# A change to a kernel

A Trainium2 kernel in Tile. Each change is traced through the code before it is run; then its result is given, and at the end why.

## The inputs

From the reference program:

~~~python
kernel_name = 'mk_hybrid_d1_jaxref_r8_52f1ac'
~~~

The reference program's inputs, by name, type and shape:

~~~text
L0_attn_a_x: float32 [1, 2048, 256]
L0_attn_a_Wq: float32 [256, 256]
L0_attn_a_bq: float32 [256]
L0_attn_a_Wk: float32 [64, 256]
L0_attn_a_bk: float32 [64]
L0_attn_a_Wv: float32 [64, 256]
L0_attn_a_bv: float32 [64]
L0_attn_a_Wo: float32 [256, 256]
L0_attn_a_bo: float32 [256]
L0_attn_b_Wq: float32 [256, 256]
L0_attn_b_Wk: float32 [256, 256]
L0_attn_b_Wv: float32 [256, 256]
L0_attn_b_Wo: float32 [256, 256]
L0_ffn_gate_W_packed: int32 [2048, 128]
L0_ffn_gate_scales: float32 [2048, 8]
L0_ffn_up_W_packed: int32 [2048, 128]
L0_ffn_up_scales: float32 [2048, 8]
L0_ffn_down_W_packed: int32 [256, 1024]
L0_ffn_down_scales: float32 [256, 64]
~~~

## The kernel

This version passes the check below. Lines that stand in the diff are not repeated here, as marked.

~~~python
from contextlib import ExitStack
import concourse.bass as bass
import concourse.tile as tile
from concourse import mybir
from concourse._compat import with_exitstack
from concourse.masks import make_identity
F32 = mybir.dt.float32
U8 = mybir.dt.uint8
U32 = mybir.dt.uint32
I32 = mybir.dt.int32
FP8 = mybir.dt.float8e4
AF = mybir.ActivationFunctionType
ALU = mybir.AluOpType
AX = mybir.AxisListType
PSUM = bass.MemoryType.PSUM
P = 128
S = 2048
D = 256
NH = 16
HD = 16
NKV = 4
NG = NH // 4
MLP = 2048
NFC = MLP // P
TB = 512
NB = S // TB
NT = TB // P
EPS = 1e-5
NEG = -3.0e38
QK_SCALE = HD ** -0.5
GELU_A = 0.044715
# ... lines 32 to 48 stand in the diff
    tc: tile.TileContext,
    x: bass.AP,
    wq_a: bass.AP,
    wk_a: bass.AP,
    wv_a: bass.AP,
    wo_a: bass.AP,
    bq: bass.AP,
    bk: bass.AP,
    bv: bass.AP,
    bo: bass.AP,
    wq_b: bass.AP,
    wk_b: bass.AP,
    wv_b: bass.AP,
    wo_b: bass.AP,
    gate_p: bass.AP,
    gate_s: bass.AP,
    up_p: bass.AP,
    up_s: bass.AP,
    down_p: bass.AP,
    down_s: bass.AP,
    rope_cos: bass.AP,
    rope_sin: bass.AP,
    out: bass.AP,
# ... lines 72 to 80 stand in the diff
        return psum.tile([P, 512], F32, tag="m", name="ps_m")
    xt = []
    for b in range(NB):
        xb = const.tile([P, NT, D], F32, tag=f"x{b}", name=f"x{b}")
        nc.sync.dma_start(
# ... lines 86 to 103 stand in the diff
        nc.scalar.dma_start(out=bqkv[:, at : at + n], in_=src.broadcast_to([P, n]))
    cos_t = const.tile([P, S // P, HD], F32, tag="cos", name="cos_t")
# ... lines 106 to 150 stand in the diff
        return xn
    def dequant_steps(pool):
        def unpack(src, scale, lo, hi):
            q = pool.tile([P, TB], I32, tag="dq_q", name="dq_q")
            nc.sync.dma_start(out=q, in_=src) if len(src.shape) == 2 else nc.sync.dma_start(
                out=q.rearrange("p (c h) -> p c h", h=D), in_=src
            )
            s = pool.tile([P, TB], F32, tag="dq_s", name="dq_s")
            for r in range(8):
                rows = s[16 * r : 16 * (r + 1), :]
                row = scale(r)
                if len(row.shape) == 3:
                    rows = rows.rearrange("p (c h) -> p c h", h=D)
                nc.gpsimd.dma_start(out=rows, in_=row.broadcast_to(list(rows.shape)))
            b8 = pool.tile([P, TB], U8, tag="dq_b", name="dq_b")
            nc.gpsimd.tensor_copy(b8, q.bitcast(U8).rearrange("p (n k) -> p n k", k=4)[:, :, 0])
            w = b8.bitcast(U32)
            n = TB // 4
            mag, sgn = 0x1C1C1C1C, 0x80808080
            t = pool.tile([P, n], U32, tag="dq_t", name="dq_t")
            v = pool.tile([P, n], U32, tag="dq_v", name="dq_v")
            nc.vector.tensor_scalar(t, w, 2, mag, ALU.logical_shift_left, ALU.bitwise_and)
            nc.vector.tensor_scalar(v, w, 4, sgn, ALU.logical_shift_left, ALU.bitwise_and)
            el = pool.tile([P, n], U32, tag="dq_l", name="dq_l")
            nc.vector.tensor_tensor(el, t, v, ALU.bitwise_or)
            t2 = pool.tile([P, n], U32, tag="dq_t2", name="dq_t2")
            v2 = pool.tile([P, n], U32, tag="dq_v2", name="dq_v2")
            nc.vector.tensor_scalar(t2, w, 2, mag, ALU.logical_shift_right, ALU.bitwise_and)
            nc.vector.tensor_scalar(v2, w, sgn, None, ALU.bitwise_and)
            eh = pool.tile([P, n], U32, tag="dq_h", name="dq_h")
            nc.vector.tensor_tensor(eh, t2, v2, ALU.bitwise_or)
            for bits, to in ((el, lo), (eh, hi)):
                code, sc = bits.bitcast(FP8), s
                if len(to.shape) == 3:
                    code = code.rearrange("p (c h) -> p c h", h=D)
                    sc = sc.rearrange("p (c h) -> p c h", h=D)
                nc.vector.scalar_tensor_tensor(to, code, 64.0, sc, ALU.mult, ALU.mult)
        steps = []
        for k in range(MLP // TB):
            cols = slice(k * TB, (k + 1) * TB)
            for src, sc, w in ((gate_p, gate_s, wg), (up_p, up_s, wu)):
                steps.append(
                    lambda src=src, sc=sc, w=w, cols=cols: unpack(
                        src[:, cols], lambda r: sc[r : r + 1, cols], w[:, 0, cols], w[:, 1, cols]
                    )
                )
        d_p = down_p.rearrange("(c p) h -> p c h", p=P)
        d_s = down_s.rearrange("(c r) h -> r c h", r=8)
        for k in range(4):
            cc = slice(2 * k, 2 * k + 2)
            w = wd[:, 4 * k : 4 * k + 4, :].rearrange("p (c b) h -> p b c h", b=2)
            steps.append(
                lambda cc=cc, w=w: unpack(
                    d_p[:, cc, :], lambda r: d_s[r : r + 1, cc, :], w[:, 0], w[:, 1]
# ... lines 205 to 523 stand in the diff
    from concourse.bass_utils import run_bass_kernel_spmd
    def weight(name):
        return np.ascontiguousarray(np.asarray(inputs[name]).T)
    def row(name):
        return np.ascontiguousarray(inputs[name]).reshape(1, -1)
    def features(name):
        a = np.asarray(inputs[name]).T
        a = a.reshape(a.shape[0], MLP // 256, P, 2).transpose(0, 1, 3, 2)
        return np.ascontiguousarray(a).reshape(-1, MLP)
    inv_freq = np.float32(1.0) / np.float32(10000.0) ** (
        np.arange(0, HD, 2, dtype=np.float32) / np.float32(HD)
    )
    freqs = np.arange(S, dtype=np.float32)[:, None] * inv_freq[None, :]
    cos = np.repeat(np.cos(freqs), 2, axis=1)
    sin = np.stack((-np.sin(freqs), np.sin(freqs)), axis=-1).reshape(S, HD)
    a, b, f = "L0_attn_a_", "L0_attn_b_", "L0_ffn_"
    arrays = {
        "x": np.ascontiguousarray(inputs[a + "x"]).reshape(S, D),
        "wq_a": weight(a + "Wq"), "wk_a": weight(a + "Wk"), "wv_a": weight(a + "Wv"),
        "wo_a": weight(a + "Wo"),
        "bq": row(a + "bq"), "bk": row(a + "bk"), "bv": row(a + "bv"), "bo": row(a + "bo"),
        "wq_b": weight(b + "Wq"), "wk_b": weight(b + "Wk"), "wv_b": weight(b + "Wv"),
        "wo_b": weight(b + "Wo"),
        "gate_p": features(f + "gate_W_packed"), "gate_s": features(f + "gate_scales"),
        "up_p": features(f + "up_W_packed"), "up_s": features(f + "up_scales"),
        "down_p": weight(f + "down_W_packed"), "down_s": weight(f + "down_scales"),
        "rope_cos": np.ascontiguousarray(cos, dtype=np.float32),
        "rope_sin": np.ascontiguousarray(sin, dtype=np.float32),
    }
    nc = bacc.Bacc("TRN2", target_bir_lowering=False, num_devices=1)
    args = [
        nc.dram_tensor(name, v.shape, mybir.dt.from_np(v.dtype), kind="ExternalInput").ap()
        for name, v in arrays.items()
    ]
    args.append(nc.dram_tensor("out", (S, D), F32, kind="ExternalOutput").ap())
    with tile.TileContext(nc) as tc:
        tile_hybrid_layers(tc, *args)
    r = run_bass_kernel_spmd(nc, [arrays], core_ids=[0])
    return r.results[0]["out"].reshape(1, S, D)
~~~

## The check

Each version is built for the chip and then run in the instruction-level simulator with its race detector on. The run must end, and the outputs must be finite and agree with the reference within bounds. A version can fail by a data race, a semaphore race, a deadlock, NaN or inf, wrong values, a read of memory that it has not written, or a refusal by the build. The simulator fills memory that was never written with NaN and refuses most reads of bytes that still belong to an earlier tile. Tile gives a tile its slot at its first write; tiles of one tag take their slots in the order in which the code first writes them, while other ready work may be reordered; a deadlock over slots is found when the kernel is built. The race detector takes semaphore waits and drains, with what follows from them, as order. Queue order serves between TensorE's matmuls and transposes, except in the row-tile case below; on another engine it does not order a compute instruction's write after an earlier compute instruction's read, whatever the distance. It also counts as data races, when nothing orders them, two engines on one PSUM bank and 32-partition quadrant, reads included; two matmuls from different row tiles of one tiling mode into one bank and quadrant; and two Pool instructions in which different Q7 cores both read or both write the same 16 partitions, the cores being counted from each operand's start partition. A wait on an engine's compute instruction covers its earlier compute instructions. Most reads of SBUF or PSUM bytes last written under another tensor's name are refused, padding included.

## Change 1, to the kernel above

~~~diff
--- before.py
+++ after.py
@@ -32,17 +32,33 @@
 GELU_C = 0.7978845608028654
 VW = HD + 1
 V_PAD = 32 - VW
-def weave(main, side):
-    done = 0
-    for n, step in enumerate(main):
-        step()
-        want = (n + 1) * len(side) // len(main)
-        while done < want:
-            side[done]()
-            done += 1
-    while done < len(side):
-        side[done]()
-        done += 1
+def staged(stages, n):
+    return [
+        lambda f=f, i=at - k: f(i)
+        for at in range(n + len(stages) - 1)
+        for k, f in reversed(list(enumerate(stages)))
+        if 0 <= at - k < n
+    ]
+class Fill:
+    def __init__(self):
+        self.queue = []
+        self.ahead = 0.0
+    def add(self, pieces):
+        self.queue += pieces
+    def spend(self, cost):
+        self.ahead += cost
+        while self.queue and self.ahead >= self.queue[0][0]:
+            piece = self.queue.pop(0)
+            self.ahead -= piece[0]
+            piece[1]()
+        if not self.queue:
+            self.ahead = 0.0
+    def flush(self, upto=None):
+        while self.queue and (upto is None or any(p[2] == upto for p in self.queue)):
+            self.queue.pop(0)[1]()
+        self.ahead = 0.0
+    def left(self):
+        return sum(p[0] for p in self.queue)
 @with_exitstack
 def tile_hybrid_layers(
     ctx: ExitStack,
@@ -72,9 +88,12 @@
 ):
     nc = tc.nc
     const = ctx.enter_context(tc.tile_pool(name="const", bufs=1))
+    wts = ctx.enter_context(tc.tile_pool(name="wts", bufs=1))
     psum = ctx.enter_context(tc.tile_pool(name="psum", bufs=1, space=PSUM))
     def ps_s():
-        return psum.tile([P, 2, 512], F32, tag="s", name="ps_s", bufs=3)
+        return psum.tile([P, 2, 512], F32, tag="s", name="ps_s", bufs=2)
+    def ps_g():
+        return psum.tile([P, 512], F32, tag="g", name="ps_g", bufs=2)
     def ps_av():
         return psum.tile([P, 512], F32, tag="av", name="ps_av")
     def ps_m():
@@ -86,18 +105,18 @@
             out=xb, in_=x[b * TB : (b + 1) * TB, :].rearrange("(t p) d -> p t d", p=P)
         )
         xt.append(xb)
-    def load_w(parts, tag):
+    def load_w(parts, tag, queue):
         width = sum(w.shape[1] for w in parts)
-        t = const.tile([P, 2, width], F32, tag=tag, name=tag)
+        t = wts.tile([P, 2, width], F32, tag=tag, name=tag)
         at = 0
         for w in parts:
             n = w.shape[1]
-            nc.scalar.dma_start(
+            queue.dma_start(
                 out=t[:, :, at : at + n], in_=w.rearrange("(c p) n -> p c n", p=P)
             )
             at += n
         return t
-    wqkv_a = load_w([wq_a, wk_a, wv_a], "wqkv_a")
+    wqkv_a = load_w([wq_a, wk_a, wv_a], "wqkv", nc.scalar)
     bqkv = const.tile([P, D + 2 * 64], F32, tag="bqkv", name="bqkv")
     for src, at in ((bq, 0), (bk, D), (bv, D + 64)):
         n = src.shape[1]
@@ -106,45 +125,57 @@
     sin_t = const.tile([P, S // P, HD], F32, tag="sin", name="sin_t")
     nc.scalar.dma_start(out=cos_t, in_=rope_cos.rearrange("(t p) d -> p t d", p=P))
     nc.scalar.dma_start(out=sin_t, in_=rope_sin.rearrange("(t p) d -> p t d", p=P))
-    wo_a_t = load_w([wo_a], "wo_a")
+    wo_a_t = load_w([wo_a], "wo", nc.scalar)
     bo_t = const.tile([P, D], F32, tag="bo", name="bo_t")
     nc.scalar.dma_start(out=bo_t, in_=bo.broadcast_to([P, D]))
-    wqkv_b = load_w([wq_b, wk_b, wv_b], "wqkv_b")
-    wo_b_t = load_w([wo_b], "wo_b")
+    wqkv_t, wo_ts = {0: wqkv_a}, {0: wo_a_t}
+    def load_second():
+        wqkv_t[1] = load_w([wq_b, wk_b, wv_b], "wqkv", nc.sync)
     ident = const.tile([P, P], F32, tag="ident", name="ident")
     make_identity(nc, ident)
-    mask = const.tile([P, TB], F32, tag="mask", name="mask")
+    mask = const.tile([P, 1, P], F32, tag="mask", name="mask")
     nc.gpsimd.memset(mask, 0.0)
     nc.gpsimd.affine_select(
-        out=mask[:, TB - P :], in_=mask[:, TB - P :], pattern=[[-1, P]],
+        out=mask, in_=mask, pattern=[[0, 1], [-1, P]],
         compare_op=ALU.is_ge, fill=NEG, base=0, channel_multiplier=1,
-    )
-    mask_k = const.tile([P, 2, P], F32, tag="mask_k", name="mask_k")
-    nc.gpsimd.memset(mask_k, 0.0)
-    nc.gpsimd.affine_select(
-        out=mask_k, in_=mask_k, pattern=[[0, 2], [1, P]],
-        compare_op=ALU.is_ge, fill=NEG, base=0, channel_multiplier=-1,
     )
     neg_half = const.tile([P, NT], F32, tag="neg_half", name="neg_half")
     nc.gpsimd.memset(neg_half, -0.5)
     wg = const.tile([P, 2, MLP], F32, tag="wg", name="wg")
     wu = const.tile([P, 2, MLP], F32, tag="wu", name="wu")
     wd = const.tile([P, NFC, D], F32, tag="wd", name="wd")
+    q_pad = const.tile([P, NT, NG, 4, 32], F32, tag="q_pad", name="q_pad")
+    nc.gpsimd.memset(q_pad, 0.0)
+    k_pads = []
+    for n in range(2):
+        k_pad = const.tile([P, NG, 4, 32], F32, tag=f"k_pad{n}", name=f"k_pad{n}")
+        nc.gpsimd.memset(k_pad, 0.0)
+        nc.gpsimd.memset(k_pad[:, :, :, HD : HD + 1], 1.0)
+        k_pads.append(k_pad)
+    vv = []
+    for b in range(NB):
+        v_b = const.tile([P, NT, NH * VW + V_PAD], F32, tag=f"v{b}", name=f"v{b}")
+        nc.gpsimd.memset(v_b, 0.0)
+        ones = v_b[:, :, : NH * VW].rearrange("p t (h c) -> p t h c", c=VW)
+        nc.gpsimd.memset(ones[:, :, :, HD : HD + 1], 1.0)
+        vv.append(v_b)
     small = ctx.enter_context(tc.tile_pool(name="small", bufs=2))
-    def layernorm_stats(xb):
-        stats = small.tile([P, NT, 6], F32, tag="stats", name="stats")
-        mv = small.tile([P, NT, 2], F32, tag="mv", name="mv")
-        for i in range(NT):
+    wk = ctx.enter_context(tc.tile_pool(name="wk", bufs=2))
+    def layernorm_stats(xb, tiles, tag):
+        stats = small.tile([P, NT, 6], F32, tag="stats" + tag, name="stats")
+        mv = small.tile([P, NT, 2], F32, tag="mv" + tag, name="mv")
+        for i in tiles:
             nc.vector.bn_stats(stats[:, i, :], xb[:, i, :])
             nc.vector.bn_aggr(mv[:, i, :], stats[:, i, :])
-        ve = small.tile([P, NT], F32, tag="ve", name="ve")
-        nc.vector.tensor_scalar(ve, mv[:, :, 1], EPS, None, ALU.add)
-        rstd = small.tile([P, NT], F32, tag="rstd", name="rstd")
-        nc.gpsimd.tensor_tensor(rstd, ve, neg_half, ALU.pow)
+        own = slice(tiles[0], tiles[-1] + 1)
+        ve = small.tile([P, NT], F32, tag="ve" + tag, name="ve")
+        nc.vector.tensor_scalar(ve[:, own], mv[:, own, 1], EPS, None, ALU.add)
+        rstd = small.tile([P, NT], F32, tag="rstd" + tag, name="rstd")
+        nc.gpsimd.tensor_tensor(rstd[:, own], ve[:, own], neg_half[:, own], ALU.pow)
         return mv, rstd
-    def normed(xb, i, stats):
+    def normed(xb, i, stats, tag):
         mv, rstd = stats
-        xn = small.tile([P, D], F32, tag="xn", name="xn", bufs=3)
+        xn = small.tile([P, D], F32, tag="xn" + tag, name="xn", bufs=1)
         nc.vector.tensor_scalar(
             xn, xb[:, i, :], mv[:, i, 0:1], rstd[:, i : i + 1], ALU.subtract, ALU.mult
         )
@@ -205,319 +236,363 @@
                 )
             )
         return steps
-    def attention(first, wqkv, wo_t, extra_steps):
-        kvh = NKV if first else NH
-        vw = kvh * VW + V_PAD
-        with ExitStack() as es:
-            kv = es.enter_context(tc.tile_pool(name="kv", bufs=1))
-            wk = es.enter_context(tc.tile_pool(name="wk", bufs=2))
-            extra = extra_steps(wk) if extra_steps else []
-            q_pad = kv.tile([P, NT, NG, 4, 32], F32, tag="q_pad", name="q_pad")
-            nc.gpsimd.memset(q_pad, 0.0)
-            k_pads = []
-            for n in range(2):
-                k_pad = kv.tile([P, NG, 4, 32], F32, tag=f"k_pad{n}", name=f"k_pad{n}")
-                nc.gpsimd.memset(k_pad, 0.0)
-                nc.gpsimd.memset(k_pad[:, :, :, HD : HD + 1], 1.0)
-                k_pads.append(k_pad)
-            kT, vv = [], []
-            for b in range(NB):
-                kT.append(kv.tile([P, NG, TB], F32, tag=f"kT{b}", name=f"kT{b}"))
-                v_b = kv.tile([P, NT, vw], F32, tag=f"v{b}", name=f"v{b}")
-                nc.gpsimd.memset(v_b, 0.0)
-                ones = v_b[:, :, : kvh * VW].rearrange("p t (h c) -> p t h c", c=VW)
-                nc.gpsimd.memset(ones[:, :, :, HD : HD + 1], 1.0)
-                vv.append(v_b)
-            q1T = {}
-            q2T = {}
-            att = {}
-            def prep_steps(b):
-                xb = xt[b]
-                held = {}
-                def begin():
-                    held["stats"] = layernorm_stats(xb)
-                    q1T[b] = wk.tile([P, NG, TB], F32, tag="q1T", name="q1T", bufs=1)
-                def project(i):
-                    xn = normed(xb, i, held["stats"])
-                    if first:
-                        nc.gpsimd.tensor_tensor(xb[:, i, :], xb[:, i, :], bo_t, ALU.add)
-                    pt = ps_m()
-                    for c in range(2):
-                        nc.tensor.transpose(
-                            pt[:, c * P : (c + 1) * P], xn[:, c * P : (c + 1) * P], ident
-                        )
-                    xnT = wk.tile([P, 2, P], F32, tag="xnT", name="xnT")
-                    nc.scalar.copy(xnT, pt[:, : 2 * P].rearrange("p (c t) -> p c t", c=2))
-                    width = wqkv.shape[2]
-                    k_pad = k_pads[i % 2]
-                    v_to = vv[b][:, i, : kvh * VW].rearrange("p (h c) -> p h c", c=VW)[:, :, :HD]
-                    q_to = q_pad[:, i].rearrange("p g j c -> p (g j) c")[:, :, :HD]
-                    if first:
-                        pq = ps_s()[:, 0, :]
-                        for c in range(2):
-                            nc.tensor.matmul(
-                                pq[:, :width], lhsT=xnT[:, c, :], rhs=wqkv[:, c, :],
-                                start=(c == 0), stop=(c == 1),
-                            )
-                        qkv = wk.tile([P, width], F32, tag="qkv", name="qkv")
-                        nc.vector.tensor_tensor(qkv, pq[:, :width], bqkv, ALU.add)
-                        nqk = NH + NKV
-                        qk = qkv[:, : nqk * HD].rearrange("p (h d) -> p h d", d=HD)
-                        t = b * NT + i
-                        cos_b = cos_t[:, t : t + 1, :].broadcast_to([P, nqk, HD])
-                        m1 = wk.tile([P, nqk, HD], F32, tag="m1", name="m1")
-                        nc.gpsimd.tensor_tensor(m1, qk, cos_b, ALU.mult)
-                        m2 = wk.tile([P, nqk, HD], F32, tag="m2", name="m2")
-                        pair = qk.rearrange("p h (f two) -> p h f two", two=2)
-                        m2p = m2.rearrange("p h (f two) -> p h f two", two=2)
-                        sin_p = sin_t[:, t : t + 1, :].rearrange("p h (f two) -> p h f two", two=2)
-                        for to, of in ((0, 1), (1, 0)):
-                            nc.gpsimd.tensor_tensor(
-                                m2p[:, :, :, to], pair[:, :, :, of],
-                                sin_p[:, :, :, to].broadcast_to([P, nqk, HD // 2]), ALU.mult,
-                            )
-                        nc.vector.tensor_tensor(q_to, m1[:, :NH, :], m2[:, :NH, :], ALU.add)
-                        k1, k2 = (
-                            m[:, NH:, :].unsqueeze(2).broadcast_to([P, NKV, 4, HD]) for m in (m1, m2)
-                        )
-                        nc.vector.tensor_tensor(k_pad[:, :, :, :HD], k1, k2, ALU.add)
-                        nc.scalar.copy(
-                            v_to, qkv[:, nqk * HD :].rearrange("p (h d) -> p h d", d=HD)
-                        )
-                    else:
-                        pt = ps_s()
-                        pq, pv = pt[:, 0, :], pt[:, 1, :]
-                        for c in range(2):
-                            nc.tensor.matmul(
-                                pq, lhsT=xnT[:, c, :], rhs=wqkv[:, c, : 2 * D],
-                                start=(c == 0), stop=(c == 1),
-                            )
-                        for c in range(2):
-                            nc.tensor.matmul(
-                                pv[:, :D], lhsT=xnT[:, c, :], rhs=wqkv[:, c, 2 * D :],
-                                start=(c == 0), stop=(c == 1),
-                            )
-                        heads = pq.rearrange("p (h d) -> p h d", d=HD)
-                        nc.vector.tensor_copy(q_to, heads[:, :NH, :])
-                        nc.scalar.copy(
-                            k_pad.rearrange("p g j c -> p (g j) c")[:, :, :HD], heads[:, NH:, :]
-                        )
-                        nc.scalar.copy(v_to, pv[:, :D].rearrange("p (h d) -> p h d", d=HD))
-                def turn(i):
-                    toks = slice(i * P, (i + 1) * P)
-                    for of, to, pt in (
-                        (k_pads[i % 2], kT[b], ps_m()), (q_pad[:, i], q1T[b], ps_s()[:, 0, :])
-                    ):
-                        for g in range(NG):
-                            nc.tensor.transpose(
-                                pt[:, g * P : (g + 1) * P],
-                                of[:, g].rearrange("p j c -> p (j c)"), ident,
-                            )
-                        nc.scalar.copy(to[:, :, toks], pt.rearrange("p (g t) -> p g t", g=NG))
-                steps = [begin]
-                for i in range(NT):
-                    steps += [lambda i=i: project(i), lambda i=i: turn(i)]
-                return steps
-            def max_steps(b, g):
-                held = {}
-                def begin():
-                    held["mx"] = wk.tile([P, NT, 4, NB], F32, tag="mx", name="mx")
-                def scores(i, c):
-                    w = TB if c < b else (i + 1) * P
-                    pts = [ps_s(), ps_s()]
-                    for j in range(4):
-                        rows = slice(32 * j, 32 * j + HD)
-                        nc.tensor.matmul(
-                            pts[j // 2][:, j % 2, :w],
-                            lhsT=q1T[b][rows, g, i * P : (i + 1) * P],
-                            rhs=kT[c][rows, g, :w], start=True, stop=True,
-                        )
-                    to = held["mx"][:, i, :, c]
-                    if c < b:
-                        for pr in range(2):
-                            nc.vector.tensor_reduce(
-                                to[:, 2 * pr : 2 * pr + 2], pts[pr], AX.X, ALU.max
-                            )
-                    else:
-                        for j in range(4):
-                            junk = wk.tile([P, TB], F32, tag="junk", name="junk", bufs=1)
-                            nc.vector.tensor_tensor_reduce(
-                                out=junk[:, :w], in0=pts[j // 2][:, j % 2, :w],
-                                in1=mask[:, TB - w :], scale=1.0, scalar=NEG,
-                                op0=ALU.add, op1=ALU.max, accum_out=to[:, j : j + 1],
-                            )
-                def end():
-                    nc.vector.tensor_reduce(
-                        q_pad[:, :, g, :, HD], held["mx"][:, :, :, : b + 1], AX.X, ALU.max,
-                        negate=True,
-                    )
-                    pt = ps_m()
-                    for i in range(NT):
-                        nc.tensor.transpose(
-                            pt[:, i * P : (i + 1) * P],
-                            q_pad[:, i, g].rearrange("p j c -> p (j c)"), ident,
-                        )
-                    q2T[b, g] = wk.tile([P, TB], F32, tag="q2T", name="q2T")
-                    nc.scalar.copy(q2T[b, g], pt)
-                return (
-                    [begin]
-                    + [lambda i=i, c=c: scores(i, c) for i in range(NT) for c in range(b + 1)]
-                    + [end]
-                )
-            def value_steps(b, g):
-                nk = NT * (b + 1)
-                held = {"pending": None}
-                def begin():
-                    held["av"] = ps_av()
-                def values():
-                    kt, q0, es_ = held["pending"]
-                    for j in range(4):
-                        h = g if first else 4 * g + j
-                        nc.tensor.matmul(
-                            held["av"][32 * j : 32 * j + 32, q0:],
-                            lhsT=vv[kt // NT][:, kt % NT, h * VW : h * VW + 32],
-                            rhs=es_[j // 2][:, j % 2, q0:],
-                            start=(kt == 0), stop=(kt == nk - 1),
-                        )
-                def key_tile(kt):
-                    q0 = max(0, kt - NT * b) * P
-                    es_ = []
-                    pts = [ps_s(), ps_s()]
-                    for j in range(4):
-                        rows = slice(32 * j, 32 * j + HD + 1)
-                        nc.tensor.matmul(
-                            pts[j // 2][:, j % 2, q0:],
-                            lhsT=kT[kt // NT][rows, g, (kt % NT) * P : (kt % NT + 1) * P],
-                            rhs=q2T[b, g][rows, q0:], start=True, stop=True,
-                        )
-                    for pt in pts:
-                        if kt >= NT * b:
-                            nc.vector.tensor_tensor(
-                                pt[:, :, q0 : q0 + P], pt[:, :, q0 : q0 + P], mask_k, ALU.add
-                            )
-                        e = wk.tile([P, 2, TB], F32, tag="e", name="e", bufs=4)
-                        nc.scalar.activation(e[:, :, q0:], pt[:, :, q0:], AF.Exp, scale=QK_SCALE)
-                        es_.append(e)
-                    if held["pending"] is not None:
-                        values()
-                    held["pending"] = (kt, q0, es_)
-                def end():
-                    values()
-                    o = wk.tile([P, TB], F32, tag="o", name="o")
-                    nc.scalar.copy(o, held["av"])
-                    pt = ps_m()
-                    for i in range(NT):
-                        nc.tensor.transpose(
-                            pt[:, i * P : (i + 1) * P], o[:, i * P : (i + 1) * P], ident
-                        )
-                    heads = pt.rearrange("p (t j c) -> p t j c", t=NT, c=32)
-                    rec = wk.tile([P, NT, 4], F32, tag="rec", name="rec")
-                    nc.vector.reciprocal(rec, heads[:, :, :, HD])
-                    if g == 0:
-                        att[b] = wk.tile([P, NT, NG, 4, HD], F32, tag="att", name="att", bufs=1)
+    kT, q1T, q2T, att = {}, {}, {}, {}
+    def qkv_steps(layer, b):
+        first = layer == 0
+        wqkv = wqkv_t[layer]
+        kvh = NH if layer else NKV
+        xb = xt[b]
+        held = {}
+        def begin():
+            held["stats"] = layernorm_stats(xb, range(NT), "a")
+            nc.gpsimd.memset(q_pad[:, :, :, :, HD : HD + 1], 0.0)
+            q1T[layer, b] = wk.tile([P, NG, TB], F32, tag="q1T", name="q1T", bufs=1)
+            kT[layer, b] = wk.tile([P, NG, TB], F32, tag="kT", name="kT", bufs=4)
+        def norm(i):
+            held["xn", i] = normed(xb, i, held["stats"], "a")
+            if first:
+                nc.gpsimd.tensor_tensor(xb[:, i, :], xb[:, i, :], bo_t, ALU.add)
+        def turn_x(i):
+            xn = held["xn", i]
+            pt = ps_m()
+            for c in range(2):
+                nc.tensor.transpose(pt[:, c * P : (c + 1) * P], xn[:, c * P : (c + 1) * P], ident)
+            xnT = wk.tile([P, 2, P], F32, tag="xnT", name="xnT", bufs=1)
+            nc.scalar.copy(xnT, pt[:, : 2 * P].rearrange("p (c t) -> p c t", c=2))
+            held["xnT", i] = xnT
+        def project(i):
+            xnT = held["xnT", i]
+            width = wqkv.shape[2]
+            k_pad = k_pads[i % 2]
+            v_to = vv[b][:, i, : kvh * VW].rearrange("p (h c) -> p h c", c=VW)[:, :, :HD]
+            q_to = q_pad[:, i].rearrange("p g j c -> p (g j) c")[:, :, :HD]
+            if first:
+                pq = ps_s()[:, 0, :]
+                for c in range(2):
+                    nc.tensor.matmul(
+                        pq[:, :width], lhsT=xnT[:, c, :], rhs=wqkv[:, c, :],
+                        start=(c == 0), stop=(c == 1),
+                    )
+                qkv = wk.tile([P, width], F32, tag="qkv", name="qkv", bufs=1)
+                nc.vector.tensor_tensor(qkv, pq[:, :width], bqkv, ALU.add)
+                nqk = NH + NKV
+                qk = qkv[:, : nqk * HD].rearrange("p (h d) -> p h d", d=HD)
+                t = b * NT + i
+                cos_b = cos_t[:, t : t + 1, :].broadcast_to([P, nqk, HD])
+                m1 = wk.tile([P, nqk, HD], F32, tag="m1", name="m1", bufs=1)
+                nc.gpsimd.tensor_tensor(m1, qk, cos_b, ALU.mult)
+                m2 = wk.tile([P, nqk, HD], F32, tag="m2", name="m2", bufs=1)
+                pair = qk.rearrange("p h (f two) -> p h f two", two=2)
+                m2p = m2.rearrange("p h (f two) -> p h f two", two=2)
+                sin_p = sin_t[:, t : t + 1, :].rearrange("p h (f two) -> p h f two", two=2)
+                for to, of in ((0, 1), (1, 0)):
+                    nc.gpsimd.tensor_tensor(
+                        m2p[:, :, :, to], pair[:, :, :, of],
+                        sin_p[:, :, :, to].broadcast_to([P, nqk, HD // 2]), ALU.mult,
+                    )
+                held["m", i] = m1, m2
+                nc.scalar.copy(v_to, qkv[:, nqk * HD :].rearrange("p (h d) -> p h d", d=HD))
+            else:
+                pt = ps_s()
+                pq, pv = pt[:, 0, :], pt[:, 1, :]
+                for c in range(2):
+                    nc.tensor.matmul(
+                        pq, lhsT=xnT[:, c, :], rhs=wqkv[:, c, : 2 * D],
+                        start=(c == 0), stop=(c == 1),
+                    )
+                for c in range(2):
+                    nc.tensor.matmul(
+                        pv[:, :D], lhsT=xnT[:, c, :], rhs=wqkv[:, c, 2 * D :],
+                        start=(c == 0), stop=(c == 1),
+                    )
+                heads = pq.rearrange("p (h d) -> p h d", d=HD)
+                nc.vector.tensor_copy(q_to, heads[:, :NH, :])
+                nc.scalar.copy(
+                    k_pad.rearrange("p g j c -> p (g j) c")[:, :, :HD], heads[:, NH:, :]
+                )
+                nc.scalar.copy(v_to, pv[:, :D].rearrange("p (h d) -> p h d", d=HD))
+        def rotate(i):
+            if first:
+                m1, m2 = held["m", i]
+                q_to = q_pad[:, i].rearrange("p g j c -> p (g j) c")[:, :, :HD]
+                nc.vector.tensor_tensor(q_to, m1[:, :NH, :], m2[:, :NH, :], ALU.add)
+                k1, k2 = (m[:, NH:, :].unsqueeze(2).broadcast_to([P, NKV, 4, HD]) for m in (m1, m2))
+                nc.vector.tensor_tensor(k_pads[i % 2][:, :, :, :HD], k1, k2, ALU.add)
+        def turn(of, to, pt, i):
+            toks = slice(i * P, (i + 1) * P)
+            for g in range(NG):
+                nc.tensor.transpose(
+                    pt[:, g * P : (g + 1) * P], of[:, g].rearrange("p j c -> p (j c)"), ident
+                )
+            nc.scalar.copy(to[:, :, toks], pt.rearrange("p (g t) -> p g t", g=NG))
+        def turn_k(i):
+            turn(k_pads[i % 2], kT[layer, b], ps_m(), i)
+        def turn_q(i):
+            turn(q_pad[:, i], q1T[layer, b], ps_s()[:, 0, :], i)
+        return [begin] + staged([norm, turn_x, project, rotate, turn_k, turn_q], NT)
+    def max_steps(layer, b, g):
+        held = {}
+        def begin():
+            held["mx"] = wk.tile([P, NT, 4, NB], F32, tag="mx", name="mx")
+        def scores(i, c):
+            w = TB if c < b else (i + 1) * P
+            pts = [ps_s(), ps_s()]
+            for j in range(4):
+                rows = slice(32 * j, 32 * j + 32)
+                nc.tensor.matmul(
+                    pts[j // 2][:, j % 2, :w],
+                    lhsT=q1T[layer, b][rows, g, i * P : (i + 1) * P],
+                    rhs=kT[layer, c][rows, g, :w], start=True, stop=True,
+                )
+            to = held["mx"][:, i, :, c]
+            for pr, pt in enumerate(pts):
+                if c == b:
                     nc.vector.tensor_tensor(
-                        att[b][:, :, g], heads[:, :, :, :HD],
-                        rec.unsqueeze(3).broadcast_to([P, NT, 4, HD]), ALU.mult,
-                    )
-                return [begin] + [lambda kt=kt: key_tile(kt) for kt in range(nk)] + [end]
-            def out_steps(b):
-                def project(i):
-                    flat = att[b][:, i].rearrange("p g j c -> p (g j c)")
-                    pt = ps_m()
-                    for c in range(2):
-                        nc.tensor.transpose(
-                            pt[:, c * P : (c + 1) * P], flat[:, c * P : (c + 1) * P], ident
-                        )
-                    aT = wk.tile([P, 2, P], F32, tag="aT", name="aT")
-                    nc.scalar.copy(aT, pt[:, : 2 * P].rearrange("p (c t) -> p c t", c=2))
-                    po = ps_s()[:, 0, :]
-                    for c in range(2):
-                        nc.tensor.matmul(
-                            po[:, :D], lhsT=aT[:, c, :], rhs=wo_t[:, c, :],
-                            start=(c == 0), stop=(c == 1),
-                        )
-                    nc.vector.tensor_tensor(xt[b][:, i, :], po[:, :D], xt[b][:, i, :], ALU.add)
-                return [lambda i=i: project(i) for i in range(NT)]
-            units = [(b, g) for b in range(NB) for g in range(NG)]
-            for step in prep_steps(0) + max_steps(0, 0):
-                step()
-            per_unit = -(-len(extra) // (len(units) // 2))
-            for n, (b, g) in enumerate(units):
-                side = []
-                if g == 0 and b > 0:
-                    side += out_steps(b - 1)
-                side += extra[n * per_unit : (n + 1) * per_unit]
-                if n + 1 < len(units):
-                    nb, ng = units[n + 1]
-                    if nb > b:
-                        side += prep_steps(nb)
-                    side += max_steps(nb, ng)
-                weave(value_steps(b, g), side)
-            for step in out_steps(NB - 1):
-                step()
-    def mlp(last):
-        with tc.tile_pool(name="ff", bufs=2) as ff:
-            xnT = {}
-            def prep_steps(b):
-                held = {}
-                def begin():
-                    held["stats"] = layernorm_stats(xt[b])
-                    xnT[b] = ff.tile([P, 2, TB], F32, tag="xnT", name="xnT")
-                def turn(i):
-                    xn = normed(xt[b], i, held["stats"]).rearrange("p (f two) -> p two f", two=2)
-                    pt = ps_m()
-                    for c in range(2):
-                        nc.tensor.transpose(pt[:, c * P : (c + 1) * P], xn[:, c, :], ident)
-                    nc.scalar.copy(
-                        xnT[b][:, :, i * P : (i + 1) * P],
-                        pt[:, : 2 * P].rearrange("p (c t) -> p c t", c=2),
-                    )
-                return [begin] + [lambda i=i: turn(i) for i in range(NT)]
-            for step in prep_steps(0):
-                step()
-            for b in range(NB):
-                inter = ff.tile([P, NFC, TB], F32, tag="inter", name="inter")
-                def features(fc, b=b, inter=inter):
-                    pt = ps_s()
-                    for k, w in ((0, wg), (1, wu)):
-                        for c in range(2):
-                            nc.tensor.matmul(
-                                pt[:, k, :], lhsT=w[:, c, fc * P : (fc + 1) * P],
-                                rhs=xnT[b][:, c, :], start=(c == 0), stop=(c == 1),
-                            )
-                    gate, up = pt[:, 0, :], pt[:, 1, :]
-                    sq = ff.tile([P, TB], F32, tag="sq", name="sq")
-                    nc.scalar.activation(sq, gate, AF.Square)
-                    po = ff.tile([P, TB], F32, tag="po", name="po")
-                    nc.gpsimd.tensor_scalar(po, sq, GELU_A, 1.0, ALU.mult, ALU.add)
-                    u = ff.tile([P, TB], F32, tag="u", name="u")
-                    nc.vector.tensor_tensor(u, gate, po, ALU.mult)
-                    th = ff.tile([P, TB], F32, tag="th", name="th")
-                    nc.scalar.activation(th, u, AF.Tanh, scale=GELU_C)
-                    a = ff.tile([P, TB], F32, tag="a", name="a")
-                    nc.vector.scalar_tensor_tensor(a, th, 1.0, gate, ALU.add, ALU.mult)
-                    nc.vector.scalar_tensor_tensor(
-                        inter[:, fc, :], a, 0.5, up, ALU.mult, ALU.mult
-                    )
-                weave(
-                    [lambda fc=fc: features(fc) for fc in range(NFC)],
-                    prep_steps(b + 1) if b + 1 < NB else [],
-                )
-                for i in range(NT):
-                    po = ps_m() if i % 2 else ps_av()
-                    for fc in range(NFC):
-                        nc.tensor.matmul(
-                            po[:, :D], lhsT=inter[:, fc, i * P : (i + 1) * P], rhs=wd[:, fc, :],
-                            start=(fc == 0), stop=(fc == NFC - 1),
-                        )
-                    nc.vector.tensor_tensor(xt[b][:, i, :], po[:, :D], xt[b][:, i, :], ALU.add)
-                    if last:
-                        r = (b * NT + i) * P
-                        nc.sync.dma_start(out=out[r : r + P, :], in_=xt[b][:, i, :])
-    attention(True, wqkv_a, wo_a_t, dequant_steps)
-    mlp(False)
-    attention(False, wqkv_b, wo_b_t, None)
-    mlp(True)
+                        pt[:, :, w - P : w], pt[:, :, w - P : w],
+                        mask.broadcast_to([P, 2, P]), ALU.add,
+                    )
+                nc.vector.tensor_reduce(
+                    to[:, 2 * pr : 2 * pr + 2], pt[:, :, :w], AX.X, ALU.max
+                )
+        def gather():
+            nc.vector.tensor_reduce(
+                q_pad[:, :, g, :, HD], held["mx"][:, :, :, : b + 1], AX.X, ALU.max, negate=True
+            )
+        def turn():
+            pt = ps_m()
+            for i in range(NT):
+                nc.tensor.transpose(
+                    pt[:, i * P : (i + 1) * P], q_pad[:, i, g].rearrange("p j c -> p (j c)"), ident
+                )
+            q2T[layer, b, g] = wk.tile([P, TB], F32, tag="q2T", name="q2T")
+            nc.scalar.copy(q2T[layer, b, g], pt)
+        return (
+            [begin]
+            + [lambda i=i, c=c: scores(i, c) for i in range(NT) for c in range(b + 1)]
+            + [gather]
+        ), turn
+    def value_steps(layer, b, g):
+        nk = NT * (b + 1)
+        held = {"pending": None}
+        def values():
+            kt, q0, es_ = held["pending"]
+            if kt == 0:
+                held["av"] = ps_av()
+            for j in range(4):
+                h = 4 * g + j if layer else g
+                nc.tensor.matmul(
+                    held["av"][32 * j : 32 * j + 32, q0:],
+                    lhsT=vv[kt // NT][:, kt % NT, h * VW : h * VW + 32],
+                    rhs=es_[j // 2][:, j % 2, q0:],
+                    start=(kt == 0), stop=(kt == nk - 1),
+                )
+        def key_tile(kt):
+            q0 = max(0, kt - NT * b) * P
+            es_ = []
+            pts = [ps_s(), ps_s()]
+            for j in range(4):
+                rows = slice(32 * j, 32 * j + 32)
+                nc.tensor.matmul(
+                    pts[j // 2][:, j % 2, q0:],
+                    lhsT=kT[layer, kt // NT][rows, g, (kt % NT) * P : (kt % NT + 1) * P],
+                    rhs=q2T[layer, b, g][rows, q0:], start=True, stop=True,
+                )
+            for pt in pts:
+                e = wk.tile([P, 2, TB], F32, tag="e", name="e", bufs=4)
+                nc.scalar.activation(e[:, :, q0:], pt[:, :, q0:], AF.Exp, scale=QK_SCALE)
+                if kt >= NT * b:
+                    nc.gpsimd.affine_select(
+                        out=e[:, :, q0 : q0 + P], in_=e[:, :, q0 : q0 + P],
+                        pattern=[[0, 2], [1, P]], compare_op=ALU.is_ge, fill=0.0, base=0,
+                        channel_multiplier=-1,
+                    )
+                es_.append(e)
+            if held["pending"] is not None:
+                values()
+            held["pending"] = (kt, q0, es_)
+        def end():
+            values()
+            o = wk.tile([P, TB], F32, tag="o", name="o", bufs=1)
+            nc.scalar.copy(o, held["av"])
+            held["o"] = o
+        def divide():
+            o = held["o"]
+            pt = ps_m()
+            for i in range(NT):
+                nc.tensor.transpose(pt[:, i * P : (i + 1) * P], o[:, i * P : (i + 1) * P], ident)
+            heads = pt.rearrange("p (t j c) -> p t j c", t=NT, c=32)
+            rec = wk.tile([P, NT, 4], F32, tag="rec", name="rec")
+            nc.vector.reciprocal(rec, heads[:, :, :, HD])
+            if g == 0:
+                att[layer, b] = wk.tile([P, NT, NG, 4, HD], F32, tag="att", name="att", bufs=1)
+            nc.vector.tensor_tensor(
+                att[layer, b][:, :, g], heads[:, :, :, :HD],
+                rec.unsqueeze(3).broadcast_to([P, NT, 4, HD]), ALU.mult,
+            )
+        costs = [(TB - max(0, kt - NT * b) * P) / TB for kt in range(nk)]
+        return [lambda kt=kt: key_tile(kt) for kt in range(nk)], costs, end, divide
+    def out_steps(layer, b):
+        held = {}
+        if layer not in wo_ts:
+            wo_ts[layer] = load_w([wo_b], "wo", nc.sync)
+        wo_t = wo_ts[layer]
+        def turn(i):
+            flat = att[layer, b][:, i].rearrange("p g j c -> p (g j c)")
+            pt = ps_m()
+            for c in range(2):
+                nc.tensor.transpose(pt[:, c * P : (c + 1) * P], flat[:, c * P : (c + 1) * P], ident)
+            aT = wk.tile([P, 2, P], F32, tag="aT", name="aT", bufs=1)
+            nc.scalar.copy(aT, pt[:, : 2 * P].rearrange("p (c t) -> p c t", c=2))
+            held[i] = aT
+        def project(i):
+            po = ps_s()[:, 0, :]
+            for c in range(2):
+                nc.tensor.matmul(
+                    po[:, :D], lhsT=held[i][:, c, :], rhs=wo_t[:, c, :],
+                    start=(c == 0), stop=(c == 1),
+                )
+            nc.vector.tensor_tensor(xt[b][:, i, :], po[:, :D], xt[b][:, i, :], ALU.add)
+        return staged([turn, project], NT)
+    def mlp_pieces(layer, b, half):
+        tiles = range(half * (NT // 2), (half + 1) * (NT // 2))
+        n = TB // 2
+        held = {}
+        def begin():
+            held["stats"] = layernorm_stats(xt[b], tiles, "f")
+            held["xnT"] = wk.tile([P, 2, n], F32, tag="ff_x", name="ff_x", bufs=1)
+            held["inter"] = wk.tile([P, NFC, n], F32, tag="inter", name="inter", bufs=1)
+        def norm(i):
+            held["xn", i] = normed(xt[b], tiles[i], held["stats"], "f")
+        def turn(i):
+            xn = held["xn", i].rearrange("p (f two) -> p two f", two=2)
+            pt = ps_m()
+            for c in range(2):
+                nc.tensor.transpose(pt[:, c * P : (c + 1) * P], xn[:, c, :], ident)
+            nc.scalar.copy(
+                held["xnT"][:, :, i * P : (i + 1) * P],
+                pt[:, : 2 * P].rearrange("p (c t) -> p c t", c=2),
+            )
+        def product(w, f2):
+            pt = ps_g()
+            for k in range(2):
+                fc = 2 * f2 + k
+                for c in range(2):
+                    nc.tensor.matmul(
+                        pt[:, k * n : (k + 1) * n], lhsT=w[:, c, fc * P : (fc + 1) * P],
+                        rhs=held["xnT"][:, c, :], start=(c == 0), stop=(c == 1),
+                    )
+            return pt
+        def inter(f2):
+            return held["inter"][:, 2 * f2 : 2 * f2 + 2, :].rearrange("p k t -> p (k t)")
+        def gate(f2):
+            pt = product(wg, f2)
+            gs = wk.tile([P, TB], F32, tag="gs", name="gs")
+            nc.scalar.copy(gs, pt)
+            cube = wk.tile([P, TB], F32, tag="cube", name="cube", bufs=1)
+            nc.gpsimd.tensor_tensor(cube, gs, gs, ALU.mult)
+            nc.gpsimd.tensor_scalar(cube, cube, GELU_A, 1.0, ALU.mult, ALU.add)
+            held["gate", f2] = gs, cube
+        def up(f2):
+            pt = product(wu, f2)
+            gs, cube = held["gate", f2]
+            nc.vector.scalar_tensor_tensor(inter(f2), gs, 0.5, pt, ALU.mult, ALU.mult)
+            nc.vector.tensor_tensor(gs, cube, gs, ALU.mult)
+            nc.scalar.activation(gs, gs, AF.Tanh, scale=GELU_C)
+        def join(f2):
+            nc.vector.scalar_tensor_tensor(
+                inter(f2), held["gate", f2][0], 1.0, inter(f2), ALU.add, ALU.mult
+            )
+        def down(i, part):
+            if part == 0:
+                held["po"] = ps_g()
+            po, t = held["po"], tiles[i]
+            for fc in range(4 * part, 4 * part + 4):
+                nc.tensor.matmul(
+                    po[:, :D], lhsT=held["inter"][:, fc, i * P : (i + 1) * P], rhs=wd[:, fc, :],
+                    start=(fc == 0), stop=(fc == NFC - 1),
+                )
+            if part == 3:
+                nc.vector.tensor_tensor(xt[b][:, t, :], po[:, :D], xt[b][:, t, :], ALU.add)
+                if layer == 1:
+                    r = (b * NT + t) * P
+                    nc.sync.dma_start(out=out[r : r + P, :], in_=xt[b][:, t, :])
+        pieces = [(0.1, begin)]
+        pieces += [(0.15, f) for f in staged([norm, turn], NT // 2)]
+        steps = staged([gate, up, join], NFC // 2)
+        pieces += [(3.6 * (NFC // 2) / len(steps), f) for f in steps]
+        for i in range(NT // 2):
+            for part in range(4):
+                pieces.append((1.8, lambda i=i, part=part: down(i, part)))
+        return [(c, f, (layer, b)) for c, f in pieces]
+    class Slices:
+        def __init__(self):
+            self.all = wk.tile([P, NFC * TB // 2], F32, tag="inter", name="dq", bufs=1)
+            self.at, self.known = 0, {}
+        def tile(self, shape, dtype, tag, name):
+            words = shape[1] * mybir.dt.size(dtype) // 4
+            places = self.known.setdefault(tag, [])
+            if len(places) < 2:
+                places.append(self.at)
+                self.at += words
+                at = places[-1]
+            else:
+                at = places[0]
+                places.reverse()
+            part = self.all[:, at : at + words]
+            return part if dtype == F32 else part.bitcast(dtype)
+    units = [(l, b, g) for l in range(2) for b in range(NB) for g in range(NG)]
+    extra = dequant_steps(Slices())
+    per_unit = -(-len(extra) // NG)
+    fill = Fill()
+    to_come = sum(p[0] for p in mlp_pieces(0, 0, 0)) * 2 * (2 * NB - 1)
+    steps_to_come = sum(sum(value_steps(*u)[1]) for u in units[NG:])
+    steps, turn = max_steps(*units[0])
+    for step in qkv_steps(0, 0) + steps + [turn]:
+        step()
+    late = []
+    for n, (l, b, g) in enumerate(units):
+        side, late = late, []
+        if g == 0 and n > 0:
+            pl, pb, _ = units[n - 1]
+            side += out_steps(pl, pb)
+            side.append(
+                lambda pl=pl, pb=pb: fill.add(mlp_pieces(pl, pb, 0) + mlp_pieces(pl, pb, 1))
+            )
+        side += extra[n * per_unit : (n + 1) * per_unit]
+        turn = None
+        if n + 1 < len(units):
+            nl, nb, ng = units[n + 1]
+            if (nl, nb) != (l, b):
+                if nl == 1:
+                    side.append(lambda nb=nb: fill.flush(upto=(0, nb)))
+                side += qkv_steps(nl, nb)
+                if (nl, nb) == (0, NB - 1):
+                    side.append(load_second)
+            steps, turn = max_steps(nl, nb, ng)
+            side += steps
+        tiles, costs, end, divide = value_steps(l, b, g)
+        done = 0
+        for k, tile_step in enumerate(tiles):
+            tile_step()
+            want = min(len(side), -(-(k + 1) * len(side) // max(1, len(tiles) - 1)))
+            while done < want:
+                side[done]()
+                done += 1
+            if n >= NG:
+                before = fill.left()
+                fill.spend(to_come / steps_to_come * costs[k])
+                to_come -= before - fill.left()
+                steps_to_come = max(1.0, steps_to_come - costs[k])
+        if turn:
+            turn()
+        end()
+        late = [divide]
+    for step in late + out_steps(1, NB - 1):
+        step()
+    fill.flush()
+    for half in range(2):
+        for piece in mlp_pieces(1, NB - 1, half):
+            piece[1]()
 def kernel(**inputs):
     import numpy as np
     import concourse.bacc as bacc
~~~

### Trace

1. Hunks in order.
- `weave` is replaced by `staged` and `Fill` (pure Python order of tracing).
- Pool `wts` is new; `ps_s` drops to 2 slots of two banks; `ps_g` is new with 2 slots of one bank.
- `load_w` takes a queue; tags `wqkv` and `wo` are shared by both layers.
- `mask` becomes [P,1,P]; `mask_k` goes. `q_pad`, `k_pads` and `vv` move to `const`.
- Layernorm gets slices and tags "a" and "f"; `xn` gets one buffer.
- Attention and MLP become `qkv_steps`, `max_steps`, `value_steps`, `out_steps` and `mlp_pieces`; `Slices` carves dequant scratch out of tag `inter`; a driver interleaves both layers.

2. PSUM banks. `ps_s` 2×2, `ps_g` 2, `ps_av` 1, `ps_m` 1: eight banks, exactly full. Can `ps_s` with two slots deadlock? `pts = [ps_s(), ps_s()]` takes both within one step, and their readers (reduce or Exp) are in that step. No step carries a `ps_s` into another. Closed.

3. SBUF in bytes per partition, padded to 32.
- const: x 16384, bqkv 1536, cos+sin 2048, bo 1024, ident 512, mask 512, neg_half 32, wg+wu+wd 49152, q_pad 8192, k_pads 4096, v 4×4608=18432. Sum 101920.
- wts: 2·768·4=6144, plus 2048: 8192. Running 110112.
- small: xn 2048, stats 384, mv 128, ve 128, rstd 128: 2816. Running 112928.
- wk: q1T 8192, kT 32768, xnT 1024, qkv 1536, m1+m2 2560, mx 512, q2T 4096, e 16384, o 2048, rec 128, att 4096, aT 1024, ff_x 2048, inter 16384, gs 4096, cube 2048. Sum 98944.
Total 211872. The Trainium skill's SBUF page gives 224 − 16 KiB, about 208 KiB, usable. It fits by about 1,000 bytes.

4. `Slices`. Words: dq_q 512, dq_s 512, seven others 128 each = 1920, twice = 3840 ≤ 4096. The third call for a tag returns `places[0]` and reverses, the fourth the other: proper alternation. All dequant views belong to one tile, so no foreign name is read. Twelve steps at `per_unit` 3 are traced by n=3; `fill.add` comes first at n=4, so the `inter` tile of the MLP is first written after every dq access is traced. Closed.

5. `wqkv` with one slot. `load_second` is appended after `qkv_steps(0,3)` at n=11; all layer 0 projections are traced before it. `wqkv_t[1]` is looked up at n=15, after the load. `wo_b` is loaded when `out_steps(1,0)` is built at n=20; `out_steps(0,3)` ran in n=16. No cycle.

6. `kT`, four slots, at the layer seam. Does `kT[1,0]` need the slot of `kT[0,0]` while key tiles 0..3 still have to read it? At n=15 the side list has divide 1, flush 1, qkv 25, max 6 = 33 for 16 tiles; want = ceil((k+1)·33/15) = 3, 5, 7, 9, 11, 14, 16. The staged order puts `turn_k(0)` at index 10, side index 13, so it runs after k=5 (want 14). Key tiles 0..3 are traced by then. Correction-free: no reader of `kT[0,0]` follows, so its release can come.

7. `vv[0]` is overwritten in the same unit. `project(0)` is side index 6, run at k=2; the values of kt=0 are traced inside `key_tile(1)`. `project(1)`, index 10, runs at k=4; values of kt=1 at k=2. `project(2)`, index 15, runs at k=6; values of kt=2 at k=3. `project(3)`, index 19, runs at k=9 (want 22; k=8 gives 20, which already includes it), values of kt=3 at k=4. Each old value is read before the overwrite, in code order, so Tile adds the wait.

8. `q_pad` and `q1T`. The new `begin` zeroes column HD. Does it wipe a maximum still needed? The begin for block b+1 is in unit (b,3); the transpose into `q2T[b,3]` is the `turn()` traced at the end of unit (b,2). `q1T` with one buffer is last read by `max_steps(b,3)`, also in unit (b,2). The matmuls now span 32 rows: q rows 17..31 are zeros from the memset, q row 16 is 0 for `q1T` and −max for `q2T`, and the k row is 1. Values hold.

9. One-buffer tiles in `staged`. Each time step runs later stages first: `turn_x(0)` before `norm(1)`, `project(0)` before `turn_x(1)`, `rotate(0)` before `project(1)`, `turn_k(i)` before `project(i+2)` on `k_pads[i % 2]`. In the MLP, `join(f-2)` precedes `gate(f)` for two `gs`, and `up(f-1)` precedes it for `cube`. `o`: divide of n−1 runs at k=0 of unit n, before `end()`. `att`: the first divide of b runs in unit (b,1), after `out_steps(b-1)` in (b,0). No slot cycle.

10. Masks. Max side: `pattern=[[0,1],[-1,P]]`, multiplier 1 keeps query p ≥ key x, added at columns w−P..w, the diagonal tile. One PSUM input and one SBUF input on VectorE, fp32. Value side: e is filled with 0 where x − p < 0, so key p ≤ query x stays. GpSimd touches only SBUF here. Exp now also sees unmasked future scores minus a causal maximum; overflow would need a scaled gap near 88. The input scale is left out, so this risk stays small but open.

11. PSUM groups. Row tiles j=0..3 go to four different banks, and a reused slot waits for its readers. In `ps_av`, start at kt=0 has q0=0 and covers each 32-partition quadrant on its own; later partial columns accumulate. In `product`, the k=0 group is finished before k=1's start clears the bits of the bank, so nothing is lost. `down` holds `po` over four pieces with no other `ps_g` in between, since the queue is FIFO and fill is the only user.

12. MLP values. cube = A·g²+1, times g, tanh with GELU_C, plus 1, times 0.5·g·up: the same formula. Half 1 uses `own` = 2:4 for ve and rstd, and `normed` reads only i in 2..3, all written. `inter(f2)` order k,t matches `pt[:, k*n:...]`. Flush of (0,nb) precedes `qkv_steps(1,nb)`; the queue tail and block 3 are run after the loop, so each output row is stored once.

13. Weighing. No certain fault was found. The riskiest new access is the `kT[1,0]` and `vv[0]` overwrite inside unit 15, closed by the `want` counts against `key_tile`. The space margin of about 1,000 bytes and the unmasked Exp are the remaining risks. The forecast is a pass.

Verdict before the run: it passes the check (chance of passing: 80 in 100).

### Result

The version produced NaN or inf.

~~~text
NonfiniteError: dt.float32@ps_s_328_set:[[1024, 128], [1, 1024]]_acted has 3 nonfinite elements, 0.002288818359375%
~~~

## Trying a fix

Step 10 left this risk open. The message's 1024 columns are a whole `ps_s` tile, read by Exp at `q0` = 0; 3 of 131072 elements are nonfinite, likely unmasked future scores overflowing. `affine_select` comes too late, so the diagonal scores need a bound before Exp.

~~~diff
--- before.py
+++ after.py
@@ -399,4 +399,8 @@
                 )
             for pt in pts:
+                if kt >= NT * b:
+                    nc.vector.tensor_scalar(
+                        pt[:, :, q0 : q0 + P], pt[:, :, q0 : q0 + P], 320.0, None, ALU.min
+                    )
                 e = wk.tile([P, 2, TB], F32, tag="e", name="e", bufs=4)
                 nc.scalar.activation(e[:, :, q0:], pt[:, :, q0:], AF.Exp, scale=QK_SCALE)
~~~

Scaled by 0.25, the bound 320 gives Exp at most 80, which is finite in fp32. Causal scores lie at or near 0 and stay untouched; `affine_select` still zeroes the future ones. No SBUF or PSUM is added, and Tile orders matmul, clamp and Exp. `ALU.min` is not used in the printed code, and a later fault that the stop hid, chiefly in layer 1, remains possible. Chance of passing: 85 in 100.

The patched version passed the check.

The patched version passed; it was not run on a chip. The clamp cures the overflow and keeps the select, but adds a VectorE operation to each diagonal score tile, where the change had taken the `mask_k` add off that engine. Two wordings need correcting: "Causal scores lie at or near 0" should be at or below 0, up to rounding, with nothing that keeps them near it; "Exp at most 80" is its scaled argument, giving about 5.5e34.

## Why change 1 failed

A subtracted maximum bounds only the scores it covers, and `mask` in `max_steps` leaves future keys out. Before the change, the `mask_k` add ahead of Exp sent those scores near −3e38, so Exp gave 0. That an inf on the way fails comes from the check and the message. On a chip any inf would lie only where the select writes 0.0, so a true select would likely give finite output; that was not run.

The trace in hindsight. Step 10 reached the place and let it go, leaving the risk as "small but open" without an argument for small. The deleted `mask_k` add had stood before Exp in the old `key_tile`, so the printed lines showed that the bound was gone. The magnitude of the inputs was not printed, so the overflow was not certain. Yet the check fails an inf on the way, so a later `fill=0.0` could not excuse it, and 80 was too high. The patched version shows that bounding the diagonal scores was enough.

Step 7 also miscounts: `project(3)` is side index 20, not 19. At k=8 `want` is 20 and does not include it; k=9, with 22, does. The conclusion stands. Step 11 calls `fill` the only user of `ps_g`, but the pieces of block 3 in layer 1 run directly after the last `fill.flush()`; its conclusion stands too. Step 13 ranked the closed `kT` and `vv` overwrite above the open one.

To carry over. When a change moves a mask from before an exponential to after it, check that the subtracted maximum covers every score the exponential now sees. If it covers only the allowed ones, treat overflow as a leading risk, since this check rejects an inf even where a later fill overwrites it.
